# A change to a kernel

A Trainium2 kernel in raw Bass. Each change is traced through the code before it is run; then its result is given, and at the end why.

## The inputs

From the reference program:

~~~python
kernel_name = 'mk_decoder_preln_d1_seqx_r4_23ee3c'
~~~

The reference program's inputs, by name, type and shape:

~~~text
x: float32 [4, 512, 512]
ctx_512: float32 [4, 512, 128]
L0_attn_weight_qkv: float32 [3072, 512]
L0_attn_weight_proj: float32 [512, 2048]
L0_ffn_gate_w: float32 [8, 512]
L0_ffn_w1: float32 [8, 352, 512]
L0_ffn_w2: float32 [8, 352, 512]
L0_ffn_w3: float32 [8, 512, 352]
L0_ffn_sw1: float32 [704, 512]
L0_ffn_sw2: float32 [704, 512]
L0_ffn_sw3: float32 [512, 704]
~~~

## The kernel

This version passes the check below. Parts that the changes do not touch are left out, as marked.

~~~python
from contextlib import ExitStack
import concourse.bass as bass
from concourse import mybir
P = 128
ALU = mybir.AluOpType
ACT = mybir.ActivationFunctionType
AX_X = mybir.AxisListType.X
F32 = mybir.dt.float32
F32R = mybir.dt.float32r
BF16 = mybir.dt.bfloat16
BATCH, SEQ, HID = 4, 512, 512
TOK_TILES = SEQ // P
TILES = BATCH * TOK_TILES
KC = HID // P
GROUPS, QPG, D = 4, 4, 128
NPROJ = QPG + 2
EPS = 1e-5
MASKED = -3.0e38
ATT_SCALE = float(D) ** -0.5
PIECES = ["k", "q0", "v", "q1", "q2", "q3"]
BLOCKS = [QPG, 0, QPG + 1, 1, 2, 3]
UNITS = QPG * TOK_TILES
# ... lines 23 to 25 left out
HALVES = 2
N_PART = 3 * KC // HALVES
class Count:
    def __init__(self, sem):
        self.sem, self.n = sem, 0
    def mark(self, ins):
        ins.then_inc(self.sem, 1)
        self.n += 1
        return self.n
    def seal(self, eng, ins):
        eng.wait_ge(self.sem, self.mark(ins))
def products(pe, dst, pairs, first=True, last=True):
    for n, (lhs, rhs) in enumerate(pairs):
        ins = pe.matmul(dst, lhs, rhs, start=(first and n == 0), stop=(last and n == len(pairs) - 1),
                        skip_group_check=not (first and last))
    return ins
def turned(pe, dst, src, ident):
# ... lines 43 to 61 stand in the diff
    for n in range(2, len(PIECES)):
        for half in range(HALVES):
            at(n - 2, "part", "part", "in", 0, n, half)
    for g in range(N_GROUP + 1):
        parts = [("out", g - 1, t, half) for t in range(TOK_TILES) for half in range(HALVES)]
        parts += [("in", g + 1, n, half) for n in range(len(PIECES)) for half in range(HALVES)]
# ... lines 68 to 89 stand in the diff
            at(u - 1, "first", "score", u)
        at(u, "first", "weigh", u)
        at(u + 1, "turn", "turn", u)
        if u % TOK_TILES == TOK_TILES - 1:
            at(u + 2, "pv", "pv", u // TOK_TILES)
    for b in range(BATCH):
        if b + 1 < BATCH:
# ... lines 97 to 114 stand in the diff
                at(g + t, "end", "stat", 3, b, t)
            at(g + 4, "end", "spread", b)
            at(g + 6, "end", "root", b)
    for m in range(ITEMS):
        s, e = max_step(m), exp_step(m)
# ... lines 120 to 139 stand in the diff
    return [op for op in PLAN if op[0] in kinds]
CHAINS = [("in", 0, 0), ("in", 0, 1)] + [op[1:4] for op in in_order("part") if op[4] == HALVES - 1]
TURNS = in_order("turn", "values", "turn_row", "turn_ctx", "turn_most", "turn_out")
ROW_OPS = [(1, 0, t) for t in range(TOK_TILES)] + [op[1:] for op in in_order("row")]
# ... lines 144 to 159 stand in the diff
        ready = count.mark(eng.bn_stats(st["stats"][:, first + t, :], src[:, t, :]))
    eng.wait_ge(count.sem, ready)
    count.mark(eng.memset(st["nt"][:, tiles], 0.0))
    for t in range(first, first + n):
# ... lines 164 to 174 left out
EXPERTS, WIDE, SHARED = 8, 352, 704
# ... lines 176 to 181 left out
TOP, CHUNK = 2, 2 * P
# ... lines 183 to 185 left out
HALF_UNITS = BATCH * SEQ // CHUNK // 2
# ... lines 187 to 208 left out
    return sum(1 if slot_of(v) is not None else 2 for v in range(u + 1))
# ... lines 210 to 214 left out
def build(nc, x, ctx_in, w_qkv_t, w_proj_t, gate_t, w1_t, w2_t, w3_t, kinds, out):
# ... lines 216 to 223 left out
    with ExitStack() as whole:
        def sem(name):
            return whole.enter_context(nc.semaphore(name))
        def keep(name, shape, dt=F32):
            return whole.enter_context(nc.sbuf_tensor(name, shape, dt))
        ps = whole.enter_context(nc.psum_tensor("ps", [P, 8, 512], F32))
        res = keep("res", [P, TILES, HID])
        ident = keep("ident", [P, P])
# ... lines 232 to 235 left out
        half = keep("half", [P, TOK_TILES])
        s_x = [sem(f"s_x{b}") for b in range(BATCH)]
        s_cst = sem("s_cst")
# ... lines 239 to 247 left out
        s_w = [sem(f"s_w_in{n}") for n in range(len(PIECES))]
# ... lines 249 to 251 left out
        s_kept = [sem(f"s_kept{n}") for n in range(len(PIECES) + QPG)]
        s_again_in = sem("s_again_in")
        s_again_out = sem("s_again_out")
        s_s = sem("s_s")
# ... lines 256 to 259 left out
        s_vs = sem("s_vs")
        s_pv = sem("s_pv")
        s_ah = sem("s_ah")
# ... lines 263 to 275 stand in the diff
        s_xmax = sem("s_xmax")
        s_mh = sem("s_mh")
        s_mq = sem("s_mq")
# ... lines 279 to 283 left out
        s_xpv = sem("s_xpv")
# ... lines 285 to 322 left out
        S_BANK, T_BANK, G_BANK, O_BANK, XS, XST, XO = 0, 1, 2, 3, 4, 5, 7
        H1, H2, H3, HY, TURN, LOGIT, RANK = 0, 1, 2, 3, 5, 7, 7
        FIRST_BANKS = [T_BANK, S_BANK, XST, XST + 1]
        pa = ExitStack()
        def sba(name, shape, dt=F32):
# ... lines 328 to 335 stand in the diff
        xrec = sba("xrec", [P, TOK_TILES, XG])
        xo = sba("xo", [P, TOK_TILES, XG, XD])
        pr = ExitStack()
        w_raw = pr.enter_context(nc.sbuf_tensor("w_raw", [P, len(PIECES), HID], F32))
        wo_raw = pr.enter_context(nc.sbuf_tensor("wo_raw", [P, QPG, HID], F32))
# ... lines 341 to 360 stand in the diff
        wh = sba("wh", [P, len(PIECES), HID], F32R)
        wl = sba("wl", [P, len(PIECES), HID], F32R)
        woh = sba("woh", [P, QPG, HID], F32R)
        wol = sba("wol", [P, QPG, HID], F32R)
        pa.close()
        n_w = len(PIECES) + QPG
        w_parts = nc.dram_tensor("w_parts", (GROUPS, n_w, 2, P, HID), F32).ap()
# ... lines 368 to 374 stand in the diff
        w12h = sbc("w12h", [P, 2, KC, 2, WIDE], F32R)
        w12l = sbc("w12l", [P, 2, KC, 2, WIDE], F32R)
        w3h = sbc("w3h", [P, 2, WC, HID], F32R)
        w3l = sbc("w3l", [P, 2, WC, HID], F32R)
        fh = sbc("fh", [P, HALF_UNITS, KC, CHUNK], F32R)
        fl = sbc("fl", [P, HALF_UNITS, KC, CHUNK], F32R)
# ... lines 381 to 427 left out
        def chain_done(eng, *chain):
            eng.wait_ge(s_g, CHAINS.index(chain) + 1)
        @block.sync
        def _(sp):
# ... lines 432 to 436 left out
            def keep_parts(kind, g, n):
                sp.wait_ge(s_wl, SPLITS.index((kind, g, n)) + 1)
                hi, lo, at = (wh, wl, n) if kind == "in" else (woh, wol, len(PIECES) + n)
                for part, w in enumerate((hi, lo)):
                    sp.dma_start(w_parts[g, at, part], w[:, n, :].bitcast(F32)).then_inc(s_kept[at], 16)
                if kind == "in" and g + 1 < GROUPS:
                    raw_in(g + 1, n)
                if kind == "out" and n == QPG - 1 and g + 1 < GROUPS:
                    raw_out(g + 1)
            for t in range(TOK_TILES):
                sp.dma_start(res[:, t, :], x_v[0][:, t, :]).then_inc(s_x[0], 16)
            for n in range(len(PIECES)):
                raw_in(0, n)
# ... lines 450 to 461 stand in the diff
            for op in PLAN:
                if op[0] == "split":
                    keep_parts(*op[1:])
                elif op[0] == "reload" and op[1] == "in":
# ... lines 466 to 482 left out
                elif op[0] == "take_ctx":
                    b = op[1]
                    if b:
                        sp.wait_ge(s_vx, KV * b)
                        sp.wait_ge(s_low, STAGED.index(("turn_ctx", b - 1)) + 1)
                    sp.dma_start(ctx_s[:, :, :], ctx_v[b]).then_inc(s_ctx, 16)
# ... lines 489 to 520 stand in the diff
                    sp.wait_ge(s_mc, m + 1)
# ... lines 522 to 529 stand in the diff
                if load < 2 or load >= 2 + N_SLOT:
                    block = EXPERTS + load % 2 if load < 2 else EXPERTS + load - 2 - N_SLOT
                else:
# ... lines 533 to 587 left out
                t = BATCH // 2 * TOK_TILES + 2 * c
                sp.dma_start(out_v[t // TOK_TILES][:, t % TOK_TILES:t % TOK_TILES + 2, :], res[:, t:t + 2, :])\
                    .then_inc(s_out, 16)
# ... lines 591 to 612 stand in the diff
            pool.memset(vx[:, :, :, XD:XD + 1].rearrange("p s t c -> p (s t) c"), 1.0).then_inc(s_cst, 1)
            powered = 1
            for op in PLAN:
                if op[0] == "spread":
                    powered += 1
                    power(op[1], powered)
                elif op[0] == "take_values":
                    m = op[1]
                    if m == 0:
# ... lines 622 to 630 stand in the diff
                        pool.wait_ge(s_res, N_GROUP * TOK_TILES)
                        pool.memset(w3_raw[:, 0, :], 0.0).then_inc(s_zero, 1)
# ... lines 633 to 636 left out
                    pool.tensor_tensor(mxs[:, 0].bitcast(F32R), xmax[:, m % 2], one, ALU.mult).then_inc(s_mh, 1)
                    pool.wait_ge(s_mh, m + 1)
                    pool.tensor_tensor(mxs[:, 1].bitcast(F32R), xmax[:, m % 2], mxs[:, 0], ALU.subtract).then_inc(s_mq, 1)
            pool.wait_ge(s_to, ITEMS)
            power(BATCH - 1, 3 * BATCH)
            pool.iota(num_i[:, :], pattern=[[1, N_SLOT]], base=0, channel_multiplier=0).then_inc(s_num, 1)
            pool.memset(ones_b[:, :], 1.0).then_inc(s_num, 1)
            pool.wait_ge(s_num, 2)
            pool.affine_select(out=before_t[:, :], in_=ones_b[:, :], compare_op=ALU.is_gt, fill=0.0, base=0,
                               pattern=[[1, P]], channel_multiplier=-1).then_inc(s_num, 1)
# ... lines 647 to 649 left out
            pool.tensor_scalar(rev[:, :], numbers, -1.0, float(EXPERTS), ALU.mult, ALU.add).then_inc(s_num, 1)
# ... lines 651 to 677 left out
        def _(pe):
            pe.wait_ge(s_cst, 8)
            def turn_row(dst, n):
                pe.wait_ge(s_row, n + 1)
                for c in range(KC):
                    ins = turned(pe, dst[:, c * P:(c + 1) * P], row[:, n % 2, c * P:(c + 1) * P], ident[:, :])
                return ins
            def tile_free(op):
# ... lines 686 to 688 left out
                before = TURNS[n - 1]
                if before in STAGED:
                    pe.wait_ge(s_low, STAGED.index(before) + 1)
                elif before[0] == "turn_row":
                    pe.wait_ge(s_xl, TOK_TILES + TURNED_X.index(before) + 1)
                else:
                    done = {"turn": s_pt, "values": s_vs, "turn_most": s_mc, "turn_out": s_to}[before[0]]
# ... lines 696 to 702 stand in the diff
            def project(dst, g, n, half):
                if half in (None, 0):
                    if g < GROUPS:
                        pe.wait_ge(s_wl, SPLITS.index(("in", g, n)) + 1)
# ... lines 707 to 710 left out
                pairs = [(w[:, n, c * P:(c + 1) * P], xx[:, c, :])
                         for w, xx in ((wh, xh), (wl, xh), (wh, xl)) for c in range(KC)]
                if half is None:
# ... lines 714 to 739 stand in the diff
            project(ps[:, O_BANK, :], 0, 1, None).then_inc(s_g, 1)
            score(0)
            for op in PLAN:
                if op[0] == "score":
                    score(op[1])
                elif op[0] == "turn":
# ... lines 746 to 748 left out
                    for j in range(u % TOK_TILES + 1):
                        ins = turned(pe, ps[:, T_BANK, j * P:(j + 1) * P], probs[:, u % 3, j * P:(j + 1) * P], ident[:, :])
                    ins.then_inc(s_t, 1)
                elif op[0] == "pv":
                    hd = op[1]
                    pe.wait_ge(s_pt, TOK_TILES * hd + TOK_TILES)
                    pe.wait_ge(s_vs, hd // QPG + 1)
                    if hd:
                        pe.wait_ge(s_al, hd)
                    for j in reversed(range(TOK_TILES)):
                        ins = pe.matmul(ps[:, O_BANK, j * P:], v_s[:, hd // QPG % 2, j, :], pt[:, j, j * P:],
                                        start=(j == TOK_TILES - 1), stop=True, skip_group_check=True)
                    ins.then_inc(s_pv, 1)
                elif op[0] == "part":
                    kind, g, n, half = op[1:]
                    if half == 0:
                        chain_free(CHAINS.index(op[1:4]))
                    ins = (project if kind == "in" else give)(ps[:, G_BANK, :], g, n, half)
                    if half == HALVES - 1:
                        ins.then_inc(s_g, 1)
                elif op[0] == "values":
                    pe.wait_ge(s_q, TAKEN.index(("in", op[1], PIECES.index("v"))) + 1)
                    tile_free(op)
                    for t in range(TOK_TILES):
                        ins = turned(pe, ps[:, T_BANK, t * P:(t + 1) * P], v_t[:, t * P:(t + 1) * P], ident[:, :])
                    ins.then_inc(s_t, 1)
                elif op[0] == "turn_row":
                    tile_free(op)
                    turn_row(ps[:, T_BANK, :], ROW_OPS.index(op[1:])).then_inc(s_t, 1)
                elif op[0] == "turn_ctx":
                    pe.wait_ge(s_ctx, 16 * op[1] + 16)
                    tile_free(op)
                    for t in range(TOK_TILES):
                        ins = turned(pe, ps[:, T_BANK, t * P:(t + 1) * P], ctx_s[:, t, :], ident[:, :])
                    ins.then_inc(s_t, 1)
                elif op[0] == "most":
                    m, r, hf = op[1:]
# ... lines 786 to 797 stand in the diff
                    tile_free(op)
                    turned(pe, ps[0:2 * XG * TOK_TILES, T_BANK, 0:P], mxs[:, :, :, :].rearrange("p c h i -> p (c h i)"),
                           ident[:, :]).then_inc(s_t, 1)
# ... lines 801 to 813 stand in the diff
                    pe.wait_ge(s_xe, KV * m + 2 * j + 2)
                    if j == 0:
                        pe.wait_ge(s_vx, m + 1)
                        if m:
# ... lines 818 to 824 stand in the diff
                    m = op[1]
                    pe.wait_ge(s_oe, m + 1)
                    tile_free(op)
                    for i in range(TOK_TILES):
                        ins = turned(pe, ps[:, T_BANK, i * P:(i + 1) * P], o_t[:, i * P:(i + 1) * P], ident[:, :])
                    ins.then_inc(s_t, 1)
            pe.wait_ge(s_to, ITEMS)
            def turn_row(n, src):
                if n >= 2:
                    pe.wait_ge(s_fl, n - 1)
                for c in range(KC):
                    ins = turned(pe, ps[:, TURN + n % 2, c * P:(c + 1) * P], src[:, c * P:(c + 1) * P], ident[:, :])
                ins.then_inc(s_ft, 1)
# ... lines 838 to 851 left out
            def logits(t):
# ... lines 853 to 855 left out
                if t < TILES // 2:
                    at = slice(t % 2 * P, (t % 2 + 1) * P)
                    hi, lo = fh[:, t // 2, :, at], fl[:, t // 2, :, at]
                else:
                    hi, lo = gate_h[:, t % 2], gate_l[:, t % 2]
                for c in range(KC):
                    pe.matmul(gate_ps[:, t, :], hi[:, c, :], gate_s[:, c, :], start=(c == 0), stop=True,
                              skip_group_check=True)
                for c in range(KC):
                    ins = pe.matmul(gate_ps[:, t, 0:EXPERTS], lo[:, c, :], gate_s[:, c, 0:EXPERTS], start=False,
                                    stop=True, skip_group_check=True)
                ins.then_inc(s_lg, 1)
            def ranks():
# ... lines 869 to 871 left out
                for n in range(1, TILES + 1):
                    ins = pe.matmul(rank_ps[:, EXPERTS * n:], ones_b[:, :], every[:, 0:EXPERTS * (TILES + 1 - n)],
                                    start=False, stop=True, skip_group_check=True)
                ins.then_inc(s_rank, 1)
            def hidden(u):
                buf = load_of(u) % 2
                first = units_of(load_of(u))[0] == u
                if slot_of(u) is not None:
                    hi, lo = sh, sl
                else:
                    hi, lo = fh[:, chunk_of(u) % HALF_UNITS], fl[:, chunk_of(u) % HALF_UNITS]
# ... lines 883 to 903 left out
                for k in range(2):
                    ins = block(ps[:, H3, k * CHUNK:(k + 1) * CHUNK], k, 2)
                ins.then_inc(s_h3, 1)
            def results(u):
                buf, first = load_of(u) % 2, units_of(load_of(u))[0] == u
# ... lines 909 to 914 left out
                for i in range(2):
# ... lines 916 to 919 left out
                    toks = slice(i * P, (i + 1) * P)
                    pairs = []
# ... lines 922 to 948 left out
        def _(act):
            def split(kind, g, n):
                hi, raw, at = (wh, w_raw, n) if kind == "in" else (woh, wo_raw, len(PIECES) + n)
                act.wait_ge(s_w[n] if kind == "in" else s_wo, 16 * g + 16)
                if g:
                    chain_done(act, kind, g - 1, n if kind == "in" else TOK_TILES - 1)
                    act.wait_ge(s_kept[at], 32 * g)
                act.copy(hi[:, n, :], raw[:, n, :]).then_inc(s_wh, 1)
            def take(g, n, src):
# ... lines 958 to 968 stand in the diff
                act.wait_ge(s_max, u + 1)
                act.activation(probs[:, u % 3, 0:w], ps[:, S_BANK, 0:w], ACT.Exp,
                               bias=nmax[:, u % 4:u % 4 + 1], accum_out=rsum[:, u % 4:u % 4 + 1]).then_inc(s_exp, 1)
            split("in", 0, 0)
            split("in", 0, 1)
            for t in range(TOK_TILES):
                act.wait_ge(s_xt, t + 1)
                act.copy(xh[:, :, t * P:(t + 1) * P],
                         ps[:, FIRST_BANKS[t], :].rearrange("p (c n) -> p c n", c=KC)).then_inc(s_xh, 1)
# ... lines 978 to 984 left out
            for op in PLAN:
                if op[0] == "score":
                    exponentials(op[1])
                elif op[0] == "split":
                    split(*op[1:])
                elif op[0] == "part":
                    if op[1] == "in" and op[4] == HALVES - 1:
                        take(op[2], op[3], ps[:, G_BANK, :])
# ... lines 993 to 1007 stand in the diff
                    if op[0] == "turn":
                        i = op[1] % TOK_TILES
                        act.copy(pt[:, 0:i + 1, i * P:(i + 1) * P],
                                 ps[:, T_BANK, 0:(i + 1) * P].rearrange("p (j n) -> p j n", n=P)).then_inc(s_pt, 1)
                    elif op[0] == "values":
                        act.copy(v_s[:, op[1] % 2, :, :],
                                 ps[:, T_BANK, :].rearrange("p (j d) -> p j d", j=TOK_TILES)).then_inc(s_vs, 1)
                    elif op[0] == "turn_row":
# ... lines 1016 to 1018 left out
                        act.copy(xh[:, :, t * P:(t + 1) * P],
                                 ps[:, T_BANK, :].rearrange("p (c n) -> p c n", c=KC)).then_inc(s_xh, 1)
                    elif op[0] == "turn_most":
                        if op[1]:
                            act.wait_ge(s_mo, 16 * op[1])
                        act.copy(mx_t[0:2 * XG * TOK_TILES, :], ps[0:2 * XG * TOK_TILES, T_BANK, 0:P]).then_inc(s_mc, 1)
# ... lines 1025 to 1031 stand in the diff
                        act.activation(xp[:, n % KEPT_XP], ps[:, XST:XST + 2, :], ACT.Exp, scale=X_SCALE).then_inc(s_xe, 1)
                elif op[0] == "xpv":
                    m, j = op[1:]
                    if j == TOK_TILES - 1:
                        act.wait_ge(s_xpv, TOK_TILES * m + TOK_TILES)
# ... lines 1037 to 1043 stand in the diff
                act.copy(dst, ps[:, TURN + n % 2, :].rearrange("p (c n) -> p c n", c=KC)).then_inc(s_fh, 1)
            def high_first(t):
                take_high(t, fh[:, t // 2, :, t % 2 * P:(t % 2 + 1) * P] if t < TILES // 2 else gate_h[:, t % 2])
# ... lines 1047 to 1050 left out
            def high_w(which, load):
# ... lines 1052 to 1058 left out
                if which < 2:
                    act.copy(w12h[:, buf, :, which, :], (w1_raw, w2_raw)[which][:, :, :]).then_inc((s_a1, s_a2)[which], 1)
                else:
                    act.copy(w3h[:, buf], w3_raw[:, :, :]).then_inc(s_a3, 1)
# ... lines 1063 to 1089 left out
            for u in range(N_FFN):
                first = units_of(load_of(u))[0] == u
# ... lines 1092 to 1104 left out
                if u == 2:
                    act.wait_ge(s_lg, TILES)
                    act.copy(glow[:, :, :], gate_ps[:, :, EXPERTS:]).then_inc(s_la, 1)
# ... lines 1108 to 1110 left out
                if u and slot_of(u - 1) is not None:
# ... lines 1112 to 1115 left out
                    act.copy(y_s[:, 0, :], ps[:, HY, :]).then_inc(s_ya, 1)
        @block.vector
        def _(dve):
            count = Count(s_dve)
            res_b = res[:, :, :].rearrange("p (b t) c -> p b t c", b=BATCH)
            def normal(dst, t):
                return dve.tensor_scalar(dst, res[:, t, :], mv[:, t, 0:1], rstd[:, t:t + 1], ALU.subtract, ALU.mult)
            def low(dst, hi, src):
                return dve.tensor_tensor(dst, src, hi.bitcast(F32), ALU.subtract)
            def split(kind, g, n):
# ... lines 1126 to 1131 stand in the diff
                dve.tensor_reduce(nmax[:, u % 4:u % 4 + 1], ps[:, S_BANK, 0:w], AX_X, ALU.max, negate=True).then_inc(s_max, 1)
            def stat(b, t):
                return count.mark(dve.bn_stats(norm["stats"][:, b * TOK_TILES + t, :], res_b[:, b, t, :]))
            def spread(b, ready):
                tiles = slice(b * TOK_TILES, (b + 1) * TOK_TILES)
# ... lines 1137 to 1147 left out
            for t in range(TOK_TILES):
                if t >= 2:
                    dve.wait_ge(s_xt, t - 1)
                normal(row[:, t % 2, :], t).then_inc(s_row, 1)
            split("in", 0, 0)
            split("in", 0, 1)
            for t in range(TOK_TILES):
# ... lines 1155 to 1162 stand in the diff
                if op[0] == "score":
                    maxima(op[1])
                elif op[0] == "weigh":
# ... lines 1166 to 1171 left out
                elif op[0] == "split":
                    split(*op[1:])
                elif op[0] == "part":
                    if op[1] == "out" and op[4] == HALVES - 1:
                        g, t = op[2:4]
# ... lines 1177 to 1182 stand in the diff
                        dve.wait_ge(s_x[b], 16)
                    elif kind == 2:
                        dve.wait_ge(s_res, TOK_TILES * (GROUPS * b + GROUPS - 1) + t + 1)
                    else:
                        dve.wait_ge(s_to, KV * b + KV)
# ... lines 1188 to 1193 left out
                elif op[0] == "row":
                    n = ROW_OPS.index(op[1:])
                    normal(row[:, n % 2, :], op[2] * TOK_TILES + op[3]).then_inc(s_row, 1)
# ... lines 1197 to 1207 stand in the diff
                    at = (slice(None), slice(None), slice(op[3] * P, (op[3] + 1) * P))
                    low(xl[at], xh[at], ps[:, T_BANK, :].rearrange("p (c n) -> p c n", c=KC)).then_inc(s_xl, 1)
                elif op[0] == "most":
                    m, r, hf = op[1:]
                    h, i = 2 * (r // TOK_TILES) + hf, r % TOK_TILES
                    if r == 0 and hf == 0 and m >= 2:
                        dve.wait_ge(s_mq, m - 1)
                    dve.wait_ge(s_xs, 16 * m + 2 * r + hf + 1)
                    dve.tensor_reduce(xmax[:, m % 2, h, i:i + 1], ps[:, XS, :], AX_X, ALU.max, negate=True).then_inc(s_xmax, 1)
                elif op[0] == "turn_out":
                    m = op[1]
                    b, kv = m // KV, m % KV
                    dve.wait_ge(s_t, TURNS.index(op) + 1)
# ... lines 1221 to 1247 left out
            def low_unit(u):
                hi, lo = (sh, sl) if slot_of(u) is not None else (fh[:, chunk_of(u) % HALF_UNITS],
                                                                  fl[:, chunk_of(u) % HALF_UNITS])
                for i in range(2):
                    toks = slice(i * P, (i + 1) * P)
                    low_of(turn_of(u, i), lo[:, :, toks], hi[:, :, toks])
            def low_w(which, load):
                buf = load % 2
                dve.wait_ge((s_a1, s_a2, s_a3)[which], load + 1)
                if which < 2:
                    dst, hi, raw = (w12l[:, buf, :, which, :], w12h[:, buf, :, which, :],
                                    (w1_raw, w2_raw)[which][:, :, :])
                else:
                    dst, hi, raw = w3l[:, buf], w3h[:, buf], w3_raw[:, :, :]
# ... lines 1262 to 1404 left out
    for part in range(3):
# ... lines 1406 to 1425 left out
~~~

## The check

Each version is built for the chip and then run in the instruction-level simulator with its race detector on. The run must end, and the outputs must be finite and agree with the reference within bounds. A version can fail by a data race, a semaphore race, a deadlock, NaN or inf, wrong values, a read of memory that it has not written, or a refusal by the build. The simulator fills memory that was never written with NaN and refuses most reads of bytes that still belong to an earlier tile.

## Change 1, to the kernel above

~~~diff
--- before.py
+++ after.py
@@ -43,19 +43,19 @@
     return pe.matmul(dst, src, ident, start=True, stop=True, is_transpose=True)
 KV, XG, XD = 8, 4, 16
 X_SCALE = XD ** -0.5
-HALF = 64
 X_ROWS, X_MAX = 3 * XD, 2
 ITEMS = BATCH * KV
 VW = 32
-KEPT, KEPT_XP = 4, 4
+KEPT, KEPT_XP, KEPT_VX = 3, 4, 4
 ITEM_LOADS = 6
 def max_step(m):
     return UNITS * (GROUPS + 1) + KV * m
 def exp_step(m):
     return max_step(m) + 13
 N_STEP = exp_step(ITEMS - 1) + 10
+PART_STEPS = [0, 1, 2, 2, 3, 3, 4, 4] + [5 + n * 11 // 12 for n in range(12)]
 def step_plan():
-    steps = [{"first": [], "a": [], "pv": [], "part": [], "b": [], "xpv": [], "turn": [], "end": []}
+    steps = [{"first": [], "pv": [], "part": [], "late": [], "cross": [], "xpv": [], "turn": [], "end": []}
              for _ in range(N_STEP)]
     def at(step, key, *op):
         steps[step][key].append(op)
@@ -68,22 +68,22 @@
         for p, part in enumerate(parts):
             if (part[0] == "out" and part[1] < 0) or (part[0] == "in" and part[1] >= N_GROUP):
                 continue
-            step = UNITS * g + 2 + p * UNITS // len(parts)
-            at(step, "part", "part", *part)
+            step = UNITS * g + PART_STEPS[p]
+            at(step, "late" if p == 1 else "part", "part", *part)
             if part[0] == "out" and part[1] % GROUPS == GROUPS - 1 and part[3]:
                 at(step + 1, "first", "stat", 2, part[1] // GROUPS, part[2])
         if g + 1 < N_GROUP:
-            at(UNITS * g + UNITS - 1, "end", "values", g + 1)
+            at(UNITS * g + 12, "end", "values", g + 1)
             if g + 1 < GROUPS:
                 for n in range(len(PIECES)):
-                    at(UNITS * g + 2 + n, "first", "split", "in", g + 1, n)
+                    at(UNITS * g + n, "first", "split", "in", g + 1, n)
             else:
-                at(UNITS * g + 2, "first", "reload", "in", g + 1)
+                at(UNITS * g, "first", "reload", "in", g + 1)
         if g < GROUPS:
             for h in range(QPG):
                 at(UNITS * g + 9 + h, "first", "split", "out", g, h)
         elif g < N_GROUP:
-            at(UNITS * g + 9, "first", "reload", "out", g)
+            at(UNITS * g + 5, "first", "reload", "out", g)
     at(3, "end", "values", 0)
     for u in range(N_UNIT):
         if u:
@@ -97,18 +97,18 @@
             g = UNITS * (GROUPS * b + 2)
             for t in range(TOK_TILES):
                 at(g + 8 + t, "end", "stat", 1, b + 1, t)
-                at(g + UNITS + 2 + t, "first", "row", 1, b + 1, t)
-                at(g + UNITS + 2 + t, "end", "turn_row", 1, b + 1, t)
+                at(g + UNITS + (0, 2, 3, 4)[t], "first", "row", 1, b + 1, t)
+                at(g + UNITS + (0, 2, 3, 4)[t], "end", "turn_row", 1, b + 1, t)
             at(g + 12, "end", "spread", b + 1)
             at(g + 14, "end", "root", b + 1)
         g = UNITS * GROUPS * (b + 1)
         at(g, "first", "take_ctx", b)
-        at(g + 8, "end", "turn_ctx", b)
-        at(g + 8, "first", "spread", b)
-        at(g + 9, "end", "root", b)
+        at(g + 5, "end", "turn_ctx", b)
+        at(g + 5, "first", "spread", b)
+        at(g + 6, "end", "root", b)
         for t in range(TOK_TILES):
-            at(g + 10 + t, "first", "row", 2, b, t)
-            at(g + 10 + t, "end", "turn_row", 2, b, t)
+            at(g + (7, 8, 10, 11)[t], "first", "row", 2, b, t)
+            at(g + (7, 8, 10, 11)[t], "end", "turn_row", 2, b, t)
         if b + 1 < BATCH:
             g = exp_step(KV * b + KV - 1) + 10
             for t in range(TOK_TILES):
@@ -120,20 +120,21 @@
         at(s - 8, "first", "take_values", m)
         at(s - 2, "end", "load_item", m)
         for r in range(KV):
-            at(s + r, "a", "most", m, r, 0)
-            at(s + r, "b", "most", m, r, 1)
-            at(e + r, "a", "alike", m, r, 1)
-            at(e + r, "b", "alike", m, r, 0)
+            at(s + r, "cross", "most", m, r, 0)
+            at(s + r, "cross", "most", m, r, 1)
+            at(e + r, "cross", "alike", m, r, 0)
+            at(e + r, "cross", "alike", m, r, 1)
         for j in range(TOK_TILES):
-            at(e + 2 * j + 2, "xpv", "xpv", m, j)
+            at(e + 4 * (j // 2) + 4, "xpv", "xpv", m, j)
         at(s + 8, "end", "split_most", m)
         at(s + 9, "end", "turn_most", m)
         at(e + 9, "end", "turn_out", m)
     ops = []
     for step in steps:
         head, tail = step["part"][:1], step["part"][1:]
-        low = sorted(step["b"], key=lambda op: op[0] == "most")
-        ops += (step["first"] + step["a"] + step["pv"] + step["turn"] + head + low + step["xpv"] + step["end"] + tail)
+        most, alike = ([op for op in step["cross"] if op[0] == kind] for kind in ("most", "alike"))
+        ops += (step["first"] + most[:1] + step["pv"] + step["xpv"] + step["turn"] + alike + head + most[1:] + step["end"]
+                + step["late"] + tail)
     return ops
 PLAN = step_plan()
 def in_order(*kinds):
@@ -144,16 +145,15 @@
 STAGED = [op for op in TURNS if op[0] == "turn_ctx" or op[:2] == ("turn_row", 2)]
 SPREADS = [0] + [op[1] for op in in_order("spread")]
 TAKEN = [op for op in CHAINS if op[0] == "in"]
+SPLIT_QK = [op for op in TAKEN if PIECES[op[2]] != "v"]
 SPLITS = [("in", 0, n) for n in range(len(PIECES))] + [op[1:] for op in in_order("split")]
 TURNED_X = [op for op in TURNS if op[:2] == ("turn_row", 1)]
 def unit_of(u):
     return u // UNITS, u // TOK_TILES % QPG, u % TOK_TILES
 def head_rows(h):
-    return slice(h % 2 * HALF, h % 2 * HALF + X_ROWS)
-def head_rows_max(h):
-    return slice(h % 2 * HALF, h % 2 * HALF + X_ROWS + X_MAX)
-def spreads(b, kind):
-    return [n for n, x in enumerate(SPREADS) if x == b][kind - 1] + 1
+    return slice(h % 2 * X_ROWS, h % 2 * X_ROWS + X_ROWS)
+def max_rows(h):
+    return slice(2 * X_ROWS + h % 2 * X_MAX, 2 * X_ROWS + h % 2 * X_MAX + X_MAX)
 def moments(eng, count, src, st, first, n, s_var):
     tiles = slice(first, first + n)
     for t in range(n):
@@ -263,13 +263,14 @@
         s_al = sem("s_al")
         s_g = sem("s_g")
         s_q = sem("s_q")
+        s_ql = sem("s_ql")
         s_res = sem("s_res")
         s_one = sem("s_one")
         s_rows1 = sem("s_rows1")
         s_ctx = sem("s_ctx")
         s_high = sem("s_high")
         s_low = sem("s_low")
-        s_so = [sem(f"s_so{n}") for n in range(2)]
+        s_so = sem("s_so")
         s_kq = [sem(f"s_kq{n}") for n in range(2)]
         s_vx = sem("s_vx")
         s_xs = sem("s_xs")
@@ -328,8 +329,8 @@
             return pa.enter_context(nc.sbuf_tensor(name, shape, dt))
         o_t = sba("o_t", [P, SEQ])
         ctx_s = sba("ctx_s", [P, TOK_TILES, KV * XD])
-        k3 = sba("k3", [P, KEPT, SEQ], F32R)
-        vx = sba("vx", [P, KEPT, TOK_TILES, VW])
+        k3 = sba("k3", [P, KEPT, 2, SEQ], F32R)
+        vx = sba("vx", [P, KEPT_VX, TOK_TILES, VW])
         xmax = sba("xmax", [P, 2, XG, TOK_TILES])
         mxs = sba("mxs", [P, 2, XG, TOK_TILES])
         mx_t = sba("mx_t", [P, P])
@@ -341,20 +342,22 @@
         pr.close()
         q3 = sba("q3", [P, KEPT, 2, SEQ], F32R)
         xp = sba("xp", [P, KEPT_XP, 2, SEQ])
-        both = sba("both", [P, 2, 2, HID], F32R)
+        both = sba("both", [P, 2, HID], F32R)
         row = sba("row", [P, 2, HID])
         xh = sba("xh", [P, KC, SEQ], F32R)
         xl = sba("xl", [P, KC, SEQ], F32R)
-        q_t = sba("q_t", [P, QPG, SEQ])
-        k_t = sba("k_t", [P, 2, SEQ])
+        qh = sba("qh", [P, QPG, SEQ], F32R)
+        ql = sba("ql", [P, QPG, SEQ], F32R)
+        kh = sba("kh", [P, 2, SEQ], F32R)
+        kl = sba("kl", [P, 2, SEQ], F32R)
         v_t = sba("v_t", [P, SEQ])
         v_s = sba("v_s", [P, 2, TOK_TILES, D])
         probs = sba("probs", [P, 3, SEQ])
         pt = sba("pt", [P, TOK_TILES, SEQ])
-        ah = sba("ah", [P, QPG + 1, SEQ], F32R)
-        al = sba("al", [P, QPG + 1, SEQ], F32R)
-        mask = sba("mask", [P, P], BF16)
-        ident_b = sba("ident_b", [P, P], BF16)
+        ah = sba("ah", [P, QPG, SEQ], F32R)
+        al = sba("al", [P, QPG, SEQ], F32R)
+        mask = sba("mask", [P, P], F32R)
+        ident_r = sba("ident_r", [P, P], F32R)
         nmax = sba("nmax", [P, 4])
         rsum = sba("rsum", [P, 4])
         rinv = sba("rinv", [P, 4])
@@ -368,7 +371,7 @@
         k_parts = nc.dram_tensor("k_parts", (2, 3, P, SEQ), F32).ap()
         q_parts = nc.dram_tensor("q_parts", (2, 3, HID, SEQ), F32).ap()
         max_parts = nc.dram_tensor("max_parts", (2, 2 * XG * TOK_TILES, P), F32).ap()
-        ones_rows = nc.dram_tensor("ones_rows", (X_MAX, SEQ), F32).ap()
+        k_rest = nc.dram_tensor("k_rest", (2, SEQ), F32).ap()
         pc = ExitStack()
         def sbc(name, shape, dt=F32):
             return pc.enter_context(nc.sbuf_tensor(name, shape, dt))
@@ -450,12 +453,15 @@
             raw_out(0)
             for b in range(1, BATCH):
                 sp.dma_start(res[:, b * TOK_TILES:(b + 1) * TOK_TILES, :], x_v[b]).then_inc(s_x[b], 16)
-            sp.wait_ge(s_one, 1)
-            sp.dma_start(ones_rows, o_t[0:X_MAX, :]).then_inc(s_rows1, 16)
-            sp.wait_ge(s_rows1, 16)
+            sp.wait_ge(s_one, 2)
+            for n in range(2):
+                sp.dma_start(k_rest[n:n + 1, :], o_t[32 * n:32 * n + 1, :]).then_inc(s_rows1, 16)
+            sp.wait_ge(s_rows1, 32)
             for hf in range(2):
-                for slot in range(KEPT):
-                    sp.dma_start(k3[hf * HALF + X_ROWS:hf * HALF + X_ROWS + X_MAX, slot, :].bitcast(F32), ones_rows)\
+                for n, at in enumerate((max_rows(hf), max_rows(1 - hf), head_rows(1 - hf))):
+                    rows = at.stop - at.start
+                    sp.dma_start(k3[at, :, hf, :].bitcast(F32),
+                                 k_rest[min(n, 1):min(n, 1) + 1, :].unsqueeze(1).to_broadcast([rows, KEPT, SEQ]))\
                         .then_inc(s_rows1, 16)
             for n in range(len(PIECES)):
                 keep_parts("in", 0, n)
@@ -489,32 +495,31 @@
                 elif op in STAGED:
                     n = STAGED.index(op)
                     sp.wait_ge(s_low, n + 1)
-                    hi, lo = both[:, n % 2, 0, :].bitcast(F32), both[:, n % 2, 1, :].bitcast(F32)
+                    hi, lo = both[:, 0, :].bitcast(F32), both[:, 1, :].bitcast(F32)
                     if op[0] == "turn_ctx":
                         for part, src in enumerate((hi, lo, hi)):
-                            sp.dma_start(k_parts[op[1] % 2, part], src).then_inc(s_so[n % 2], 16)
+                            sp.dma_start(k_parts[op[1] % 2, part], src).then_inc(s_so, 16)
                     else:
                         b, t = op[2:]
                         for part, src in enumerate((hi, hi, lo)):
                             sp.dma_start(q_parts[b % 2, part].rearrange("(c p) t -> p c t", p=P)[:, :, t * P:(t + 1) * P],
-                                         src.rearrange("p (c t) -> p c t", c=KC)).then_inc(s_so[n % 2], 16)
+                                         src.rearrange("p (c t) -> p c t", c=KC)).then_inc(s_so, 16)
                 elif op[0] == "load_item":
                     m = op[1]
                     b, kv = m // KV, m % KV
                     if kv == 0:
                         stored = len([x for x in STAGED if x[1 if x[0] == "turn_ctx" else 2] <= b])
-                        for par in range(2):
-                            sp.wait_ge(s_so[par], 48 * ((stored + 1 - par) // 2))
+                        sp.wait_ge(s_so, 48 * stored)
                     if m >= KEPT:
                         sp.wait_ge(s_st, KV * (m - KEPT + 1))
                     if m >= 2:
                         sp.wait_ge(s_kq[m % 2], ITEM_LOADS * 16 * (m // 2))
                     for hf in range(2):
-                        sp.dma_start(k3[hf * HALF:hf * HALF + X_ROWS, m % KEPT, :].bitcast(F32),
+                        sp.dma_start(k3[head_rows(hf), m % KEPT, hf, :].bitcast(F32),
                                      k_parts[b % 2, :, kv * XD:(kv + 1) * XD, :]).then_inc(s_kq[m % 2], 16)
                         for g in range(2):
                             first = (kv * XG + 2 * g + hf) * XD
-                            sp.dma_start(q3[hf * HALF:hf * HALF + X_ROWS, m % KEPT, g, :].bitcast(F32),
+                            sp.dma_start(q3[head_rows(hf), m % KEPT, g, :].bitcast(F32),
                                          q_parts[b % 2, :, first:first + XD, :]).then_inc(s_kq[m % 2], 16)
                 elif op[0] == "turn_most":
                     m = op[1]
@@ -522,8 +527,7 @@
                     sp.dma_start(max_parts[m % 2], mx_t[0:2 * XG * TOK_TILES, :]).then_inc(s_mo, 16)
                     sp.wait_ge(s_mo, 16 * m + 16)
                     for hf in range(2):
-                        at = hf * HALF + X_ROWS
-                        sp.dma_start(q3[at:at + X_MAX, m % KEPT].rearrange("c g (i t) -> c g i t", i=TOK_TILES).bitcast(F32),
+                        sp.dma_start(q3[max_rows(hf), m % KEPT].rearrange("c g (i t) -> c g i t", i=TOK_TILES).bitcast(F32),
                                      max_parts[m % 2].rearrange("(c g f i) t -> f c g i t", c=2, g=2, f=2)[hf])\
                             .then_inc(s_mx[m % 2], 16)
             def load_piece(which, load):
@@ -591,22 +595,26 @@
             sp.wait_ge(s_out, 16 * (2 + HALF_UNITS))
         @block.gpsimd
         def _(pool):
+            pool.memset(o_t[0:32, :], 1.0).then_inc(s_one, 1)
+            pool.memset(o_t[32:64, :], 0.0).then_inc(s_one, 1)
+            pool.wait_ge(s_one, 2)
             pool.memset(ident[:, :], 0.0).then_inc(s_cst, 1)
-            pool.memset(ident_b[:, :], 0.0).then_inc(s_cst, 1)
-            pool.memset(mask[:, :], 0.0).then_inc(s_cst, 1)
+            triangle = probs[:, 0, 0:P]
+            pool.memset(triangle, 0.0).then_inc(s_cst, 1)
             pool.memset(half[:, :], -0.5).then_inc(s_cst, 1)
             pool.memset(ones[:, :], 1.0).then_inc(s_cst, 1)
-            pool.wait_ge(s_cst, 5)
-            for t in (ident, ident_b):
-                pool.affine_select(out=t[:, :], in_=t[:, :], compare_op=ALU.not_equal, fill=1.0, base=0,
-                                   pattern=[[-1, P]], channel_multiplier=1).then_inc(s_cst, 1)
-            pool.affine_select(out=mask[:, :], in_=mask[:, :], compare_op=ALU.is_ge, fill=MASKED, base=0,
+            pool.wait_ge(s_cst, 4)
+            pool.affine_select(out=ident[:, :], in_=ident[:, :], compare_op=ALU.not_equal, fill=1.0, base=0,
                                pattern=[[-1, P]], channel_multiplier=1).then_inc(s_cst, 1)
+            pool.affine_select(out=triangle, in_=triangle, compare_op=ALU.is_ge, fill=MASKED, base=0,
+                               pattern=[[-1, P]], channel_multiplier=1).then_inc(s_cst, 1)
+            pool.wait_ge(s_cst, 6)
+            pool.tensor_copy(ident_r[:, :], ident[:, :]).then_inc(s_cst, 1)
+            pool.tensor_copy(mask[:, :], triangle).then_inc(s_cst, 1)
             def power(b, value):
                 tiles = slice(b * TOK_TILES, (b + 1) * TOK_TILES)
                 pool.wait_ge(s_var, value)
                 pool.tensor_tensor(rstd[:, tiles], norm["ve"][:, tiles], half[:, :], ALU.pow).then_inc(s_pow, 1)
-            pool.memset(o_t[:, :], 1.0).then_inc(s_one, 1)
             power(0, 1)
             pool.memset(vx[:, :, :, :], 0.0).then_inc(s_cst, 1)
             pool.wait_ge(s_cst, 9)
@@ -622,9 +630,9 @@
                         pool.wait_ge(s_cst, 10)
                     if m % KV == 0:
                         pool.wait_ge(s_ctx, 16 * (m // KV) + 16)
-                    if m >= KEPT:
-                        pool.wait_ge(s_xpv, TOK_TILES * (m - KEPT + 1))
-                    pool.tensor_copy(vx[:, m % KEPT, :, 0:XD], ctx_s[:, :, m % KV * XD:(m % KV + 1) * XD]).then_inc(s_vx, 1)
+                    if m >= KEPT_VX:
+                        pool.wait_ge(s_xpv, TOK_TILES * (m - KEPT_VX + 1))
+                    pool.tensor_copy(vx[:, m % KEPT_VX, :, 0:XD], ctx_s[:, :, m % KV * XD:(m % KV + 1) * XD]).then_inc(s_vx, 1)
                 elif op[0] == "split_most":
                     m = op[1]
                     if m == ITEMS - KV:
@@ -696,7 +704,9 @@
                     pe.wait_ge(done, before[1] + 1)
             def chain_free(c):
                 before = CHAINS[c - 1]
-                if before[0] == "in":
+                if before in SPLIT_QK:
+                    pe.wait_ge(s_ql, SPLIT_QK.index(before) + 1)
+                elif before[0] == "in":
                     pe.wait_ge(s_q, TAKEN.index(before) + 1)
                 else:
                     pe.wait_ge(s_res, TOK_TILES * before[1] + before[2] + 1)
@@ -714,26 +724,28 @@
                     return products(pe, dst, pairs)
                 return products(pe, dst, pairs[half * N_PART:(half + 1) * N_PART], half == 0, half == HALVES - 1)
             def give(dst, g, t, half):
-                if half == 0 and t == 0:
-                    pe.wait_ge(s_al, QPG * g + QPG)
+                if t == 0:
+                    pe.wait_ge(s_al, QPG * g + QPG // HALVES * (half + 1))
                     if g < GROUPS:
                         pe.wait_ge(s_wl, SPLITS.index(("out", g, QPG - 1)) + 1)
                     else:
                         pe.wait_ge(s_again_out, 32 * (g - GROUPS + 1))
                 toks = slice(t * P, (t + 1) * P)
-                pairs = [(a[:, (QPG * g + h) % (QPG + 1), toks], w[:, h, :])
-                         for a, w in ((ah, woh), (ah, wol), (al, woh)) for h in range(QPG)]
+                pairs = [(a[:, h, toks], w[:, h, :])
+                         for h in range(QPG) for a, w in ((ah, woh), (ah, wol), (al, woh))]
                 return products(pe, dst, pairs[half * N_PART:(half + 1) * N_PART], half == 0, half == HALVES - 1)
             def score(u):
                 g, h, i = unit_of(u)
                 w = (i + 1) * P
                 if i == 0:
-                    pe.wait_ge(s_q, TAKEN.index(("in", g, PIECES.index(f"q{h}"))) + 1)
+                    pe.wait_ge(s_ql, SPLIT_QK.index(("in", g, PIECES.index(f"q{h}"))) + 1)
                 if u:
                     pe.wait_ge(s_exp, u)
-                pe.matmul(ps[:, S_BANK, i * P:w], ident_b[:, :], mask[:, :], start=True, stop=True)
-                pe.matmul(ps[:, S_BANK, 0:w], q_t[:, h, i * P:w], k_t[:, g % 2, 0:w],
-                          start=False, stop=True, skip_group_check=True).then_inc(s_s, 1)
+                pe.matmul(ps[:, S_BANK, i * P:w], ident_r[:, :], mask[:, :], start=True, stop=True)
+                for q, k in ((qh, kh), (qh, kl), (ql, kh)):
+                    ins = pe.matmul(ps[:, S_BANK, 0:w], q[:, h, i * P:w], k[:, g % 2, 0:w],
+                                    start=False, stop=True, skip_group_check=True)
+                ins.then_inc(s_s, 1)
             for t in range(TOK_TILES):
                 turn_row(ps[:, FIRST_BANKS[t], :], t).then_inc(s_xt, 1)
             project(ps[:, G_BANK, :], 0, 0, None).then_inc(s_g, 1)
@@ -786,12 +798,13 @@
                     h, i, n = 2 * (r // TOK_TILES) + hf, r % TOK_TILES, 16 * m + 2 * r + hf
                     if r == 0 and hf == 0:
                         if m == 0:
-                            pe.wait_ge(s_rows1, 16 * (2 * KEPT + 1))
+                            pe.wait_ge(s_rows1, 16 * 8)
                         pe.wait_ge(s_kq[m % 2], 16 * ITEM_LOADS * (m // 2 + 1))
                     if n:
                         pe.wait_ge(s_xmax, n)
-                    pe.matmul(ps[:, XS, :], q3[head_rows(h), m % KEPT, h // 2, i * P:(i + 1) * P],
-                              k3[head_rows(h), m % KEPT, :], start=True, stop=True).then_inc(s_xs, 1)
+                    rows = slice(0, 2 * X_ROWS)
+                    pe.matmul(ps[:, XS, :], q3[rows, m % KEPT, h // 2, i * P:(i + 1) * P],
+                              k3[rows, m % KEPT, hf, :], start=True, stop=True).then_inc(s_xs, 1)
                 elif op[0] == "turn_most":
                     m = op[1]
                     pe.wait_ge(s_mq, m + 1)
@@ -801,13 +814,14 @@
                 elif op[0] == "alike":
                     m, r, hf = op[1:]
                     h, j, n = 2 * (r % 2) + hf, r // 2, KV * m + r
-                    if r == 0 and hf == 1:
+                    if r == 0 and hf == 0:
                         pe.wait_ge(s_mx[m % 2], 32 * (m // 2) + 32)
-                    if n and hf == 1:
+                    if n and hf == 0:
                         pe.wait_ge(s_xe, n)
-                    ins = pe.matmul(ps[:, XST + hf, :], k3[head_rows_max(h), m % KEPT, j * P:(j + 1) * P],
-                                    q3[head_rows_max(h), m % KEPT, h // 2, :], start=True, stop=True)
-                    if hf == 0:
+                    rows = slice(0, 2 * (X_ROWS + X_MAX))
+                    ins = pe.matmul(ps[:, XST + hf, :], k3[rows, m % KEPT, hf, j * P:(j + 1) * P],
+                                    q3[rows, m % KEPT, h // 2, :], start=True, stop=True)
+                    if hf == 1:
                         ins.then_inc(s_st, 1)
                 elif op[0] == "xpv":
                     m, j = op[1:]
@@ -818,7 +832,7 @@
                             pe.wait_ge(s_oe, m)
                     for h in range(XG):
                         n = KV * m + 2 * j + h // 2
-                        ins = pe.matmul(ps[VW * h:VW * (h + 1), XO, :], vx[:, m % KEPT, j, :], xp[:, n % KEPT_XP, h % 2, :],
+                        ins = pe.matmul(ps[VW * h:VW * (h + 1), XO, :], vx[:, m % KEPT_VX, j, :], xp[:, n % KEPT_XP, h % 2, :],
                                         start=(j == 0), stop=(j == TOK_TILES - 1), tile_position=(0, VW * h))
                     ins.then_inc(s_xpv, 1)
                 elif op[0] == "turn_out":
@@ -958,11 +972,11 @@
                 act.wait_ge(s_g, CHAINS.index(("in", g, n)) + 1)
                 name = PIECES[n]
                 if name == "k":
-                    ins = act.copy(k_t[:, g % 2, :], src)
+                    ins = act.copy(kh[:, g % 2, :], src)
                 elif name == "v":
                     ins = act.copy(v_t[:, :], src)
                 else:
-                    ins = act.mul(q_t[:, int(name[1]), :], src, ATT_SCALE)
+                    ins = act.mul(qh[:, int(name[1]), :], src, ATT_SCALE)
                 ins.then_inc(s_q, 1)
             def exponentials(u):
                 w = (u % TOK_TILES + 1) * P
@@ -993,15 +1007,15 @@
                 elif op[0] == "pv":
                     hd = op[1]
                     act.wait_ge(s_pv, hd + 1)
-                    if hd > QPG:
-                        chain_done(act, "out", (hd - QPG - 1) // QPG, TOK_TILES - 1)
-                    act.copy(ah[:, hd % (QPG + 1), :], ps[:, O_BANK, :]).then_inc(s_ah, 1)
+                    if hd >= QPG:
+                        chain_done(act, "out", hd // QPG - 1, TOK_TILES - 1)
+                    act.copy(ah[:, hd % QPG, :], ps[:, O_BANK, :]).then_inc(s_ah, 1)
                 elif op in STAGED:
                     n = STAGED.index(op)
                     act.wait_ge(s_t, TURNS.index(op) + 1)
-                    if n >= 2:
-                        act.wait_ge(s_so[n % 2], 48 * (n // 2))
-                    act.copy(both[:, n % 2, 0, :], ps[:, T_BANK, :]).then_inc(s_high, 1)
+                    if n:
+                        act.wait_ge(s_so, 48 * n)
+                    act.copy(both[:, 0, :], ps[:, T_BANK, :]).then_inc(s_high, 1)
                 elif op in TURNS:
                     if op[0] != "turn_out":
                         act.wait_ge(s_t, TURNS.index(op) + 1)
@@ -1025,7 +1039,7 @@
                 elif op[0] == "alike":
                     m, r, hf = op[1:]
                     n = KV * m + r
-                    if hf == 0:
+                    if hf == 1:
                         act.wait_ge(s_st, n + 1)
                         if n >= KEPT_XP:
                             act.wait_ge(s_xpv, (n - KEPT_XP) // 2 + 1)
@@ -1037,7 +1051,7 @@
                         if m:
                             act.wait_ge(s_to, m)
                         else:
-                            act.wait_ge(s_rows1, 16)
+                            act.wait_ge(s_rows1, 32)
                         act.copy(o_t[:, :], ps[:, XO, :]).then_inc(s_oe, 1)
             def take_high(n, dst):
                 act.wait_ge(s_ft, n + 1)
@@ -1126,6 +1140,17 @@
                 dve.wait_ge(s_wh, SPLITS.index((kind, g, n)) + 1)
                 hi, lo, raw = (wh, wl, w_raw) if kind == "in" else (woh, wol, wo_raw)
                 low(lo[:, n, :], hi[:, n, :], raw[:, n, :]).then_inc(s_wl, 1)
+            def take_low(g, n, src):
+                name = PIECES[n]
+                if name == "v":
+                    return
+                dve.wait_ge(s_q, TAKEN.index(("in", g, n)) + 1)
+                if name == "k":
+                    low(kl[:, g % 2, :], kh[:, g % 2, :], src).then_inc(s_ql, 1)
+                else:
+                    h = int(name[1])
+                    dve.scalar_tensor_tensor(ql[:, h, :], src, ATT_SCALE, qh[:, h, :].bitcast(F32), ALU.mult,
+                                             ALU.subtract).then_inc(s_ql, 1)
             def maxima(u):
                 w = (u % TOK_TILES + 1) * P
                 dve.wait_ge(s_s, u + 1)
@@ -1155,8 +1180,12 @@
                 dve.wait_ge(s_xh, t + 1)
                 at = (slice(None), slice(None), slice(t * P, (t + 1) * P))
                 low(xl[at], xh[at], ps[:, FIRST_BANKS[t], :].rearrange("p (c n) -> p c n", c=KC)).then_inc(s_xl, 1)
-            for n in range(2, len(PIECES)):
+            for n in range(2, 4):
                 split("in", 0, n)
+            take_low(0, 0, ps[:, G_BANK, :])
+            for n in range(4, len(PIECES)):
+                split("in", 0, n)
+            take_low(0, 1, ps[:, O_BANK, :])
             maxima(0)
             powered = 1
             for op in PLAN:
@@ -1177,6 +1206,8 @@
                         chain_done(dve, "out", g, t)
                         tile = g // GROUPS * TOK_TILES + t
                         dve.tensor_tensor(res[:, tile, :], ps[:, G_BANK, :], res[:, tile, :], ALU.add).then_inc(s_res, 1)
+                    elif op[1] == "in" and op[4] == HALVES - 1:
+                        take_low(op[2], op[3], ps[:, G_BANK, :])
                 elif op[0] == "stat":
                     kind, b, t = op[1:]
                     if kind == 1:
@@ -1197,11 +1228,11 @@
                 elif op[0] == "pv":
                     hd = op[1]
                     dve.wait_ge(s_ah, hd + 1)
-                    low(al[:, hd % (QPG + 1), :], ah[:, hd % (QPG + 1), :], ps[:, O_BANK, :]).then_inc(s_al, 1)
+                    low(al[:, hd % QPG, :], ah[:, hd % QPG, :], ps[:, O_BANK, :]).then_inc(s_al, 1)
                 elif op in STAGED:
                     n = STAGED.index(op)
                     dve.wait_ge(s_high, n + 1)
-                    low(both[:, n % 2, 1, :], both[:, n % 2, 0, :], ps[:, T_BANK, :]).then_inc(s_low, 1)
+                    low(both[:, 1, :], both[:, 0, :], ps[:, T_BANK, :]).then_inc(s_low, 1)
                 elif op[0] == "turn_row":
                     n = TOK_TILES + TURNED_X.index(op)
                     dve.wait_ge(s_xh, n + 1)
~~~

### Trace

1. Inventory, in diff order.
- Constants: KEPT 4→3, new KEPT_VX=4, PART_STEPS, step keys "late" and "cross".
- Plan: parts, values, splits, reloads, rows, turn_ctx and spreads move; xpv is paired; the order within a step changes.
- Helpers: SPLIT_QK and max_rows are added; head_rows loses its 64 offset; spreads is removed.
- Semaphores: s_ql is new; s_so becomes one semaphore.
- Buffers: k3 [3,2,512], q3 of 3 slots, single `both`, qh/ql/kh/kl, ah/al of 4 slots, mask/ident_r in F32R; DRAM k_rest.
- SP: k_rest and k3 initialisation, staged stores, item loads.
- Pool: o_t halves, triangle in probs, two copies.
- PE: chain_free, give, score, most, alike. ACT and DVE: take/take_low, pv slots, staged waits.

2. Space. Deltas in bytes: k3 +4096, q3 −4096, both −4096, q +8192, k +4096, ah/al −4096, mask/ident +512; net +4608. Printed sizes: o_t through xo 20288; q3 12288, xp 16384, both 4096, row 4096, xh/xl 16384, q 16384, k 8192, v 6144, probs 6144, pt 8192, ah/al 16384, constants 1024, weights 40960. That gives 176960. With res 32768 and ident 512 it is 210240. The Trainium skill's SBUF page leaves about 208 KiB, so about 2,600 bytes remain. Visible norm, mv, rstd and half tensors need some hundreds of bytes. The rest stands in omitted lines, so no refusal is shown, but the margin is thin.

3. The raw weights (12288+8192=20480) lie under q3 and xp. Now q3 covers 12288 and xp the rest; `both` starts at 28672. The last raw use is split out 3 near step 60; load_item 0 is at step 78 and the first xp write at 93. SP passed s_wl in keep_parts, and ACT's later s_max waits follow DVE's splits. Ordered.

4. Are all k3 rows written? `most` reads 0:96, `alike` 0:100. For hf=0: data in 0:48, zeros in 48:96 (n=2), ones in 96:98 (n=0), zeros in 98:100 (n=1). hf=1 mirrors it. q3 gets both head blocks for each g, and max_rows 96:98 and 98:100 through turn_most. Zero rows therefore meet finite q3 values. The s_rows1 total is 2·16+6·16=128, matching `16 * 8`; the 32 is waited for before the six are issued, so ACT's wait of 32 has one meaning.

5. Three slots: load_item m at step 8m+78 waits s_st 8(m−2). Item m−3's last alike is at 80+8(m−3)+20=8m+76, earlier in PLAN. For m=3 that is s_st 8. PE increments at hf==1 and ACT exponentiates at hf==1, after both banks. The next alike hf 0 waits `s_xe, n`. s_kq: the load of m waits for the whole of m−2 (96 per item), so counts cannot mix.

6. xpv: j=0,1 at e+4 need r=0..3, done through e+3. In that step xpv precedes alike. ACT for n=4 waits s_xpv 1, n=6 waits 2, n=8 waits 3; all were issued earlier. j=2,3 at e+8 need r=7 at e+7. XO reuse keeps `s_oe, m`; turn_out at e+9 fits N_STEP. No cycle.

7. Could qh be overwritten while scores read it? New in-pieces finish at steps 5,7,9,11,13,15 of the group for k,q0,v,q1,q2,q3. Last scores are issued at 2,6,10,14 for q0..q3. ACT passed exponentials (s_max, hence s_s) and DVE passed maxima (s_s) before those takes. k is doubled by g%2. The next q0 is needed at step 15, after 7.

8. take_low: DVE waits s_q before reading G_BANK, so it does not meet ACT there. PE's chain_free waits s_ql for q/k and s_q for v. Chain 2 waits s_ql 2, covering G_BANK and O_BANK. score waits q's s_ql index, behind k's in SPLIT_QK. At startup DVE splits 2 and 3, then needs s_q 1; ACT's take needs s_g 1, which needs only splits 0 and 1 and xh/xl. Whichever way ACT's omitted lines order splits and takes, printed split("in",0,n) has no DVE wait.

9. Score arithmetic: mask start=True clears the bank's bits; hh overwrites 0:i·P and adds on the diagonal block; the other two add. Only lo·lo is lost. The scalar_tensor_tensor has one PSUM input and one SBUF input, legal on DVE, and computes src·scale−qh. −3e38 stays finite in F32R.

10. Out chains sit at 0,1(late),2,2,3,3,4,4. Half 0 has six pairs, h=0 and 1, and waits s_al 4g+2; half 1 waits 4g+4. Head 3's pv is in "pv" of step 1, before "late". Does the four-slot ah collide? pv of the next head 0 is at step 5, after chain t=3 at step 4, and ACT waits chain_done. DVE's al write follows s_ah. Closed.

11. Splits: (in,1,2) at step 2 follows chain (in,0,2) at step 0; (in,1,5) at step 5 follows step 3. Reload out at step 5 follows chain 4; reload in at step 0 follows the previous step 15. Reload's own waits are left out. values at step 12 follows v at 9; old v_s readers end at 16g+1, by PE order.

12. Rows: kind 1 at steps 64b+48,50,51,52; projections for batch b end at 64b+47 and those for b+1 begin at 64b+53. Kind 2: stat t=3 and spread are both "first" of step 5, stat appended earlier; root is 6, rows 7,8,10,11. In these steps each row buffer is reused only after DVE handled the turn two rows back.

13. Single `both`: ACT waits s_so 48n before op n. SP issues its three stores after s_low n+1, so only one op's stores are in flight. load_item waits 48·5(b+1); the last staged op is at 64b+75, the load at 64b+78. T_BANK is released by s_low.

14. Pool: s_cst counts 4, 6, 8, then 9 and 10, matching the old thresholds. triangle is read before PE's `s_cst, 8`, and ACT's first probs write lies behind that through s_s and s_max. o_t is first rewritten after s_rows1 32. The two memsets start at partitions 0 and 32.

15. Weighing: no printed line shows a race, cycle or unwritten row. The riskiest new access is `alike` reading 100 rows of k3 and q3; `16 * 8` and the s_mx wait close it. What remains is the SBUF margin with unseen small tensors. The forecast is a pass.

Verdict before the run: it passes the check (chance of passing: 77 in 100).

### Result

The version passed the check. It also gave the right result on a Trainium2 chip.

## Why change 1 passed

A near version failed with a data race:

~~~text
RaceCondition: Serialization hazard (Pool instruction with Q7 core 2 writing SBUF partitions 32-47 then Pool instruction with Q7 core 0 writing SBUF partitions 32-47): the earlier instruction is Pool instruction #13 and engine Pool is only synchronized with Pool instructions through #11 when the current instruction issues; two Q7 cores both reading, or both writing, the same 16 SBUF partitions at the same time can corrupt data and hang the Pool engine (seen on trn2 hardware). Make the Pool engine wait for the earlier instruction's completion before it issues the current one.
Earlier instruction:
[cut]
~~~

From that version to this one:

~~~diff
--- before.py
+++ after.py
@@ -596,4 +596,7 @@
         @block.gpsimd
         def _(pool):
+            pool.memset(o_t[0:32, :], 1.0).then_inc(s_one, 1)
+            pool.memset(o_t[32:64, :], 0.0).then_inc(s_one, 1)
+            pool.wait_ge(s_one, 2)
             pool.memset(ident[:, :], 0.0).then_inc(s_cst, 1)
             triangle = probs[:, 0, 0:P]
@@ -613,6 +616,4 @@
                 pool.wait_ge(s_var, value)
                 pool.tensor_tensor(rstd[:, tiles], norm["ve"][:, tiles], half[:, :], ALU.pow).then_inc(s_pow, 1)
-            pool.memset(o_t[0:32, :], 1.0).then_inc(s_one, 1)
-            pool.memset(o_t[32:64, :], 0.0).then_inc(s_one, 1)
             power(0, 1)
             pool.memset(vx[:, :, :, :], 0.0).then_inc(s_cst, 1)
~~~

The place that could most easily have broken is Pool's order at startup. The deciding rule, from the message, is that two Q7 cores must not both be writing the same 16 SBUF partitions at once. It is a real trn2 hazard, and cores count from the operand's start partition.

In `pool.memset(o_t[32:64, :], 0.0)`, core 0 therefore writes partitions 32-47. In a full-height operation such as `pool.tensor_copy(mask[:, :], triangle)`, core 2 does. Different tensors do not help. Program order does not either: the Trainium skill's GPSIMD page says that consecutive Pool instructions are no barrier between the cores.

The near version issued both `o_t` memsets after the two copies, with no Pool wait after those copies. Its message has core 2, then core 0, on partitions 32-47, with Pool synchronized only through #11. Instruction #13 is likely one of those copies, probably the `mask` one; the message does not name it.

Here both memsets come first. Between themselves they are disjoint, 0-31 against 32-63, and `pool.wait_ge(s_one, 2)` holds Pool until both complete, before the full-height `ident` memset. Without that wait the mirrored overlap, core 0 then core 2, would stand; that variant is not run. Later full-height operations all start at partition 0, so their core map agrees.

The trace in hindsight. The forecast was right. The pass rests on steps 4 to 13, which close the buffers, slots and waits, but the near version's hazard is not closed. Step 14 notes "The two memsets start at partitions 0 and 32" and stops there, never tying the start at 32 to a different core map or to `pool.wait_ge(s_one, 2)`. Step 15 puts the greatest risk in `alike` instead.

The result settles step 2's margin of about 2,600 bytes, before the small tensors, and step 8's order of ACT's left-out splits and takes. Step 11's reload waits were also left out. The second named doubt, space, is no fault in the passing version.

To carry over. When a change adds a Pool compute instruction on an operand that starts above partition 0, compare its core-to-partition map with those of the Pool neighbours before and after it, even on unrelated tensors, and look for a completion wait on each side where the maps differ.
